# Attention score and probability matmuls on half-height operand stacks: new layout of the query and key stacks, the shift rows, the maxima order and their DMAs

A Trainium2 kernel in raw Bass, reviewed for correctness before it was run.

## The reference

~~~python
import numpy as np
import jax
import jax.numpy as jnp
def _softmax(x, axis=-1):
    return jax.nn.softmax(x, axis=axis)
def _gelu(x):
    return jax.nn.gelu(x, approximate=True)
def _silu(x):
    return jax.nn.silu(x)
def _sigmoid(x):
    return jax.nn.sigmoid(x)
def _layernorm(x, axis=-1, eps=1e-05):
    m = jnp.mean(x, axis=axis, keepdims=True)
    v = jnp.var(x, axis=axis, keepdims=True)
    return (x - m) / jnp.sqrt(v + eps)
def _scatter_add(tgt, idx, src, axis=0):
    return tgt.at[idx].add(src)
def _segment_sum(src, seg, n):
    return jax.ops.segment_sum(src, seg, n)
kernel_name = 'mk_vit_tower_d1_tok_img512_r4_fe20cc'
def setup_inputs(seed: int=0):
    np.random.seed(seed)
    _w = jnp.asarray
    def _rec_inputs():
        import jax
        import jax.numpy as jnp
        _rk = jax.random.key(seed)
        x = -0.000477451 + 1.00034 * jax.random.normal(jax.random.fold_in(_rk, 1), (8, 32, 32, 29), jnp.float32)
        return x
    x = _rec_inputs()
    def _L0_tok_setup():
        import jax, jax.numpy as jnp
        import numpy as np
        import math
        H, W_DIM, D_MODEL, B = (32, 32, 128, 128)
        F_TOTAL = 29
        SEQ_LEN = H * W_DIM
        def make_pe(seq_len: int, d_model: int) -> jnp.ndarray:
            position = np.arange(seq_len, dtype=np.float32)[:, None]
            div_term = np.exp(np.arange(0, d_model, 2, dtype=np.float32) * (-math.log(10000.0) / d_model))
            pe = np.zeros((seq_len, d_model), dtype=np.float32)
            pe[:, 0::2] = np.sin(position * div_term)
            pe[:, 1::2] = np.cos(position * div_term)
            return jnp.asarray(pe)
        key = jax.random.key(seed)
        k1, k2 = jax.random.split(key)
        state_tensor = jax.random.normal(k1, (B, H, W_DIM, F_TOTAL), dtype=jnp.float32)
        W = jax.random.normal(k2, (F_TOTAL, D_MODEL), dtype=jnp.float32) * 0.05
        return {'state_tensor': state_tensor, 'W': W}
    _L0_tok_all = _L0_tok_setup()
    _L0_tok_in = {k: v for k, v in _L0_tok_all.items() if k in ('W',)}
    del _L0_tok_all
    def _L0_attn_setup():
        import math
        import jax, jax.numpy as jnp
        import numpy as np
        B, N_COLS, CHANNELS, NUM_HEADS = (128, 128, 128, 8)
        D_HEAD = CHANNELS // NUM_HEADS
        key = jax.random.key(seed)
        ks = jax.random.split(key, 9)
        s = 1.0 / math.sqrt(CHANNELS)
        x = jax.random.normal(ks[0], (B, N_COLS, CHANNELS), dtype=jnp.float32)
        Wq = jax.random.uniform(ks[1], (CHANNELS, CHANNELS), jnp.float32, -s, s)
        bq = jax.random.uniform(ks[2], (CHANNELS,), jnp.float32, -s, s)
        Wk = jax.random.uniform(ks[3], (CHANNELS, CHANNELS), jnp.float32, -s, s)
        bk = jax.random.uniform(ks[4], (CHANNELS,), jnp.float32, -s, s)
        Wv = jax.random.uniform(ks[5], (CHANNELS, CHANNELS), jnp.float32, -s, s)
        bv = jax.random.uniform(ks[6], (CHANNELS,), jnp.float32, -s, s)
        Wo = jax.random.uniform(ks[7], (CHANNELS, CHANNELS), jnp.float32, -s, s)
        bo = jax.random.uniform(ks[8], (CHANNELS,), jnp.float32, -s, s)
        return {'x': x, 'Wq': Wq, 'bq': bq, 'Wk': Wk, 'bk': bk, 'Wv': Wv, 'bv': bv, 'Wo': Wo, 'bo': bo}
    _L0_attn_all = _L0_attn_setup()
    _L0_attn_in = {k: v for k, v in _L0_attn_all.items() if k in ('Wq', 'bq', 'Wk', 'bk', 'Wv', 'bv', 'Wo', 'bo')}
    del _L0_attn_all
    def _L0_ffn_setup():
        import jax, jax.numpy as jnp
        import numpy as np
        B, T, C = (8, 256, 128)
        H = 256
        G, EG = (2, 4)
        E = G * EG
        K = 2
        LN_EPS = 1e-05
        def _swiglu(x):
            a, b = jnp.split(x, 2, axis=-1)
            return jax.nn.silu(a) * b
        key = jax.random.key(seed)
        ks = jax.random.split(key, 8)
        n = lambda k, shape, s: jax.random.normal(k, shape, dtype=jnp.float32) * s
        return {'x': n(ks[0], (B, T, C), 1.0), 'ln_scale': jnp.ones((C,), jnp.float32), 'ln_bias': jnp.zeros((C,), jnp.float32), 'shared_in_w': n(ks[1], (2 * H, C), 0.02), 'shared_out_w': n(ks[2], (C, H), 0.02), 'shared_out_b': jnp.zeros((C,), jnp.float32), 'expert_in_w': n(ks[3], (2 * H, C), 0.02), 'expert_out_weight': n(ks[4], (E, C, H), 0.02), 'expert_out_bias': jnp.zeros((E, C), jnp.float32), 'group_gate_w': n(ks[5], (G, C), 0.02), 'expert_gate_w': n(ks[6], (E, C), 0.02), 'group_bias': jnp.zeros((G,), jnp.float32), 'expert_bias': jnp.zeros((E,), jnp.float32)}
    _L0_ffn_all = _L0_ffn_setup()
    _L0_ffn_in = {k: v for k, v in _L0_ffn_all.items() if k in ('ln_scale', 'ln_bias', 'shared_in_w', 'shared_out_w', 'shared_out_b', 'expert_in_w', 'expert_out_weight', 'expert_out_bias', 'group_gate_w', 'expert_gate_w', 'group_bias', 'expert_bias')}
    del _L0_ffn_all
    return {'x': x, 'L0_tok_W': _L0_tok_in['W'], 'L0_attn_Wq': _L0_attn_in['Wq'], 'L0_attn_bq': _L0_attn_in['bq'], 'L0_attn_Wk': _L0_attn_in['Wk'], 'L0_attn_bk': _L0_attn_in['bk'], 'L0_attn_Wv': _L0_attn_in['Wv'], 'L0_attn_bv': _L0_attn_in['bv'], 'L0_attn_Wo': _L0_attn_in['Wo'], 'L0_attn_bo': _L0_attn_in['bo'], 'L0_ffn_ln_scale': _L0_ffn_in['ln_scale'], 'L0_ffn_ln_bias': _L0_ffn_in['ln_bias'], 'L0_ffn_shared_in_w': _L0_ffn_in['shared_in_w'], 'L0_ffn_shared_out_w': _L0_ffn_in['shared_out_w'], 'L0_ffn_shared_out_b': _L0_ffn_in['shared_out_b'], 'L0_ffn_expert_in_w': _L0_ffn_in['expert_in_w'], 'L0_ffn_expert_out_weight': _L0_ffn_in['expert_out_weight'], 'L0_ffn_expert_out_bias': _L0_ffn_in['expert_out_bias'], 'L0_ffn_group_gate_w': _L0_ffn_in['group_gate_w'], 'L0_ffn_expert_gate_w': _L0_ffn_in['expert_gate_w'], 'L0_ffn_group_bias': _L0_ffn_in['group_bias'], 'L0_ffn_expert_bias': _L0_ffn_in['expert_bias']}
def reference(x, L0_tok_W, L0_attn_Wq, L0_attn_bq, L0_attn_Wk, L0_attn_bk, L0_attn_Wv, L0_attn_bv, L0_attn_Wo, L0_attn_bo, L0_ffn_ln_scale, L0_ffn_ln_bias, L0_ffn_shared_in_w, L0_ffn_shared_out_w, L0_ffn_shared_out_b, L0_ffn_expert_in_w, L0_ffn_expert_out_weight, L0_ffn_expert_out_bias, L0_ffn_group_gate_w, L0_ffn_expert_gate_w, L0_ffn_group_bias, L0_ffn_expert_bias):
    import jax
    import jax.numpy as jnp
    def _L0_tok_ref(state_tensor, W):
        import jax, jax.numpy as jnp
        import numpy as np
        import math
        H, W_DIM, D_MODEL, B = (32, 32, 128, 128)
        F_TOTAL = 29
        SEQ_LEN = H * W_DIM
        def make_pe(seq_len: int, d_model: int) -> jnp.ndarray:
            position = np.arange(seq_len, dtype=np.float32)[:, None]
            div_term = np.exp(np.arange(0, d_model, 2, dtype=np.float32) * (-math.log(10000.0) / d_model))
            pe = np.zeros((seq_len, d_model), dtype=np.float32)
            pe[:, 0::2] = np.sin(position * div_term)
            pe[:, 1::2] = np.cos(position * div_term)
            return jnp.asarray(pe)
        b, h, w, f = state_tensor.shape
        s = h * w
        x = state_tensor.reshape(b, s, f)
        emb = jnp.einsum('bsf,fd->bsd', x, W)
        pe = make_pe(s * 2, W.shape[1])[:s]
        return emb + pe[None, :, :]
    def _L0_attn_ref(x, Wq, bq, Wk, bk, Wv, bv, Wo, bo):
        import math
        import jax, jax.numpy as jnp
        import numpy as np
        B, N_COLS, CHANNELS, NUM_HEADS = (128, 128, 128, 8)
        D_HEAD = CHANNELS // NUM_HEADS
        b, n, c = x.shape
        h, d = (NUM_HEADS, D_HEAD)
        def split_heads(t):
            return t.reshape(b, n, h, d).transpose(0, 2, 1, 3)
        Q = split_heads(x @ Wq + bq)
        K = split_heads(x @ Wk + bk)
        V = split_heads(x @ Wv + bv)
        scores = jnp.einsum('bhqd,bhkd->bhqk', Q, K)
        causal = jnp.tril(jnp.ones((n, n), dtype=jnp.float32))
        mask = (1.0 - causal) * -100000.0
        attn = jax.nn.softmax((scores + mask) / math.sqrt(d), axis=-1)
        out = jnp.einsum('bhqk,bhkd->bhqd', attn, V)
        out = out.transpose(0, 2, 1, 3).reshape(b, n, c)
        return out @ Wo + bo
    def _L0_ffn_ref(x, ln_scale, ln_bias, shared_in_w, shared_out_w, shared_out_b, expert_in_w, expert_out_weight, expert_out_bias, group_gate_w, expert_gate_w, group_bias, expert_bias):
        import jax, jax.numpy as jnp
        import numpy as np
        B, T, C = (8, 256, 128)
        H = 256
        G, EG = (2, 4)
        E = G * EG
        K = 2
        LN_EPS = 1e-05
        def _swiglu(x):
            a, b = jnp.split(x, 2, axis=-1)
            return jax.nn.silu(a) * b
        Bx, Tx, Cx = x.shape
        S = Bx * Tx
        flat = x.reshape(S, Cx)
        mu = flat.mean(-1, keepdims=True)
        var = ((flat - mu) ** 2).mean(-1, keepdims=True)
        flat = (flat - mu) * jax.lax.rsqrt(var + LN_EPS) * ln_scale + ln_bias
        h_shared = _swiglu(flat @ shared_in_w.T)
        out_shared = h_shared @ shared_out_w.T + shared_out_b
        g_logits = flat @ group_gate_w.T + group_bias
        g_idx = jnp.argmax(g_logits, axis=-1)
        e_logits = (flat @ expert_gate_w.T).reshape(S, G, EG)
        e_sel = jnp.take_along_axis(e_logits, g_idx[:, None, None], axis=1)[:, 0, :]
        e_sel = e_sel + expert_bias.reshape(G, EG)[g_idx]
        e_probs = jax.nn.softmax(e_sel, axis=-1)
        topv, topi = jax.lax.top_k(e_probs, K)
        topv = topv / (topv.sum(-1, keepdims=True) + 1e-08)
        disp = g_idx[:, None] * EG + topi
        h_expert = _swiglu(flat @ expert_in_w.T)
        rows = jnp.arange(S)[:, None]
        comb = jnp.zeros((S, E), flat.dtype).at[rows, disp].add(topv)
        cnt = jnp.zeros((S, E), flat.dtype).at[rows, disp].add(1.0)
        routed = cnt @ expert_out_bias
        for e in range(E):
            routed = routed + comb[:, e:e + 1] * (h_expert @ expert_out_weight[e].T)
        return (out_shared + routed).reshape(Bx, Tx, Cx)
    h = _L0_tok_ref(x, L0_tok_W)
    h = h + _L0_attn_ref(_layernorm(h, axis=-1), L0_attn_Wq, L0_attn_bq, L0_attn_Wk, L0_attn_bk, L0_attn_Wv, L0_attn_bv, L0_attn_Wo, L0_attn_bo)
    h = h + _L0_ffn_ref(_layernorm(h, axis=-1), L0_ffn_ln_scale, L0_ffn_ln_bias, L0_ffn_shared_in_w, L0_ffn_shared_out_w, L0_ffn_shared_out_b, L0_ffn_expert_in_w, L0_ffn_expert_out_weight, L0_ffn_expert_out_bias, L0_ffn_group_gate_w, L0_ffn_expert_gate_w, L0_ffn_group_bias, L0_ffn_expert_bias)
    return h
_drawn_inputs = setup_inputs
def setup_inputs(seed=0):
    import zlib
    import numpy as np
    out = dict(_drawn_inputs(seed))
    spreads = {'L0_ffn_ln_scale': (1.0, 0.2),
     'L0_ffn_ln_bias': (0.0, 0.1),
     'L0_ffn_shared_out_b': (0.0, 0.283),
     'L0_ffn_expert_out_bias': (0.0, 0.1),
     'L0_ffn_group_bias': (0.0, 0.1),
     'L0_ffn_expert_bias': (0.0, 0.1)}
    factors = {'L0_attn_bq': 7.963,
     'L0_attn_bk': 64.0,
     'L0_ffn_shared_in_w': 5.006,
     'L0_ffn_shared_out_w': 4.85,
     'L0_ffn_expert_in_w': 7.006,
     'L0_ffn_expert_out_weight': 7.197}
    for name, (base, spread) in spreads.items():
        noise = np.random.default_rng([zlib.crc32(name.encode()), seed]).standard_normal(out[name].shape)
        drawn = base * np.exp(spread * noise) if base else spread * noise
        out[name] = jnp.asarray(drawn.astype(out[name].dtype))
    for name, factor in factors.items():
        out[name] = (out[name] * factor).astype(out[name].dtype)
    return out
~~~

## The kernel before

This version passed the check below.

Parts that the change does not touch are left out, as marked.

~~~python
from contextlib import ExitStack
import numpy as np
import concourse.bass as bass
from concourse import mybir
F32 = mybir.dt.float32
F32R = mybir.dt.float32r
ALU = mybir.AluOpType
ACT = mybir.ActivationFunctionType
AX = mybir.AxisListType
P = 128
B, S, F = 8, 1024, 29
TILES = S // P
HALF = 512
HT = HALF // P
HEADS, DH = 8, 16
G4 = 4
HID = 256
EXPERTS, GROUPS, EG = 8, 2, 4
NGATE = GROUPS + EXPERTS
GATE_W = 32
ODD = 64
STACK = ODD + 3 * DH
SHIFT = P - 2
EPS = 1e-5
MASK = -100000.0
VW = 32
UNITS = [(0, 0), (1, 0), (0, 1), (1, 1)]
SCORE_STEPS = [(u, HT * half + t, j) for u, (g, half) in enumerate(UNITS) for t in range(HT) for j in range(G4)]
PROB_STEPS = [(u, kt) for u, (g, half) in enumerate(UNITS) for kt in range(HT * (half + 1))]
NS, NP_, NU = len(SCORE_STEPS), len(PROB_STEPS), len(UNITS)
UNIT_S = NS // NU
DIAG = [k for k, (u, kt) in enumerate(PROB_STEPS) if kt >= HT * UNITS[u][1]]
UNIT_LAST = [max(k for k, (u, _) in enumerate(PROB_STEPS) if u == v) for v in range(NU)]
KEYS_USED = max(k for k, (_, kt) in enumerate(PROB_STEPS) if kt < HT)
PT_SLOTS = 2
def prob_columns(k):
    u, kt = PROB_STEPS[k]
    q0 = max(0, kt * P - UNITS[u][1] * HALF)
    return q0, min(q0, HALF - 256)
def later(i):
    return not (isinstance(i, int) and i == 0)
IN_STEPS = [(kind, c, half) for half in range(2) for kind in (1, 0) for c in range(HID // P)]
NIN = len(IN_STEPS)
FRONT_STEPS = [("emb", 0), ("turn1", 0), ("q", 0), ("k", 0), ("v", 0), ("emb", 1), ("turn1", 1), ("q", 1), ("k", 1),
               ("v", 1)]
NF = len(FRONT_STEPS)
LN_STEPS = 2
COMBINE = 3
ROUTE = 20
# ... lines 50 to 71 left out
WEAVE = (
# ... lines 73 to 79 left out
PERIOD = period(WEAVE, streams())
FIRST = sorted((st for st in PERIOD if of_next_image(st)),
               key=lambda st: (3 if st[0] == "turn" or st[0] == "score" and st[1] >= 6 else
                               2 if st in (("q", 1), ("k", 1), ("v", 1)) else 1 if st[0] == "score" else 0))
LAST_WEAVE = (
# ... lines 85 to 88 left out
LAST = period(LAST_WEAVE, {name: [st for st in stream if not of_next_image(st)] for name, stream in streams().items()})
def build(nc, x_t, tok_w, pos, wq, wk, wv, wo, bq, bk, bv, bo, ln_s, ln_b, w_in, w_shared, w_expert, w_bias,
          w_gate, b_gate, out):
    with ExitStack() as ctx:
        def sb(name, shape, dt=F32):
            return ctx.enter_context(nc.sbuf_tensor(name, shape, dt))
        def sem(name):
            return ctx.enter_context(nc.semaphore(name))
        bank = [ctx.enter_context(nc.psum_tensor(f"bank{n}", [P, HALF], F32)) for n in (4, 5, 6, 7)]
        pair = [ctx.enter_context(nc.psum_tensor(f"pair{n}", [P, 2 * HALF], F32)) for n in range(2)]
# ... lines 99 to 116 left out
        wex_l = sb("wex_l", [P, HID // P, EXPERTS * P], F32R)
        x_sb = sb("x_sb", [F, S])
        h = sb("h", [P, TILES, P])
        stats = sb("stats", [P, TILES, 6])
        mv = sb("mv", [P, TILES, 2])
        var1 = sb("var1", [P, TILES])
        rs1 = sb("rs1", [P, TILES])
        z = sb("z", [P, TILES, P])
        zt = sb("zt", [P, S])
        zt_h, zt_l = sb("zt_h", [P, S], F32R), sb("zt_l", [P, S], F32R)
        qk_h, qk_l = sb("qk_h", [P, 2, S], F32R), sb("qk_l", [P, 2, S], F32R)
        v = sb("v", [P, TILES, HEADS, VW])
        q_stack = sb("q_stack", [P, 2, HEADS, HALF], F32R)
        k_stack = sb("k_stack", [P, HEADS // 2, S], F32R)
        mx = sb("mx", [P, NS])
        mrow_h, mrow_l = sb("mrow_h", [UNIT_S, NU, P], F32R), sb("mrow_l", [UNIT_S, NU, P], F32R)
        pt = sb("pt", [P, PT_SLOTS, G4, HALF])
        wex_sb = pt[:, 0, :, :].rearrange("p (c x) q -> p c (x q)", c=HID // P)
        win_sb = pt[:, 1, 0:2, :].rearrange("p x q -> p (x q)")
        ot = sb("ot", [P, 2, S])
        qk = ot
        rec = sb("rec", [P, TILES, HEADS])
        an, ant = z, zt
        h2 = sb("h2", [P, TILES, P])
        stats2 = sb("stats2", [P, TILES, 6])
# ... lines 142 to 192 left out
        m_turned, mh_made, ml_made = sem("max_turned"), sem("mh_made"), sem("ml_made")
        m_in = [sem(f"max_in_stack_{u}") for u in range(NU)]
        st_ready, exp_done, mask_done = sem("st_ready"), sem("exp_done"), sem("mask_done")
        pv_done, pv_taken = sem("pv_done"), sem("pv_taken")
        to_ready, rec_made, an_made = sem("to_ready"), sem("rec_made"), sem("an_made")
        ant_ready, ant_made = sem("ant_ready"), sem("ant_made")
        o_ready, h2_made = sem("o_ready"), sem("h2_made")
        stat2, mv2_made, ln2_step, z2_made = sem("stat2"), sem("mv2_made"), sem("ln2_step"), sem("z2_made")
        z2t_ready, z2t_made = sem("z2t_ready"), sem("z2t_made")
        z2h_made, z2l_made = sem("z2h_made"), sem("z2l_made")
        gl_ready, route_step, eexp_done = sem("gl_ready"), sem("route_step"), sem("eexp_done")
        in_ready, tanh_done, gate_made, hid_made = sem("in_ready"), sem("tanh_done"), sem("gate_made"), sem("hid_made")
        hidh_made, hidl_made = sem("hidh_made"), sem("hidl_made")
        cnt_ready, cnt_taken = sem("cnt_ready"), sem("cnt_taken")
        shared_ready, base_made = sem("shared_ready"), sem("base_made")
        ex_ready, sela_made, sel_made, weighted, ex_step = (
            sem(n) for n in ("ex_ready", "sela_made", "sel_made", "weighted", "ex_step"))
        out_done = [sem(f"out_done_{half}") for half in range(2)]
        zeroed, ident_made = sem("zeroed"), sem("ident_made")
        stacks_zeroed = sem("stacks_zeroed")
        went_on = sem("went_on")
        out_v = out.rearrange("b (t p) c -> b p t c", p=P)
        CONSTS = 6
        def halfs(half):
            return slice(half * HALF, (half + 1) * HALF)
        def tiles(half):
            return slice(half * HT, (half + 1) * HT)
        def front_step(i, what, half):
            return i * NF + FRONT_STEPS.index((what, half)) + 1
        def slot_summed(i, q):
            return (i * TILES + q // 4 * HT - 1 + q % 4) * COMBINE
        def words(ap):
            return ap.bitcast(F32)
        def alone(eng, semaphore, value):
# ... lines 227 to 230 left out
        def _(sp):
            def load_x(i):
                sp.dma_start(x_sb[:], x_t[:, bass.ds(i * S, S)]).then_inc(x_in, 16)
            load_x(0)
            for dst, src in ((tokw_sb, tok_w), (pos_sb, pos)):
                sp.dma_start(dst[:], src).then_inc(w_in0, 16)
            for dst, src in ((wq_sb, wq), (wk_sb, wk), (bq_sb, bq), (bk_sb, bk),
                             (wv_sb, wv), (bv_sb, bv), (bo_sb, bo)):
                sp.dma_start(dst[:], src).then_inc(w_in1, 16)
            for dst, src in ((wo_sb, wo), (lns_sb, ln_s), (lnb_sb, ln_b), (win_sb, w_in), (wshared_sb, w_shared),
                             (wex_sb, w_expert), (wbias_sb, w_bias), (wgate_sb, w_gate), (bgate_sb, b_gate)):
                sp.dma_start(dst if dst is win_sb or dst is wex_sb else dst[:], src).then_inc(w_in2, 16)
            sp.wait_ge(const_made, CONSTS)
            sp.wait_ge(stacks_zeroed, 3)
            for n in range(HEADS // 2):
                sp.dma_start(words(k_stack[SHIFT:P, n, :]), words(minus1.rearrange("r c n -> r (c n)"))).then_inc(ones_in, 16)
            def stacks(i, half, w):
                if w == 0:
                    sp.wait_ge(qkh_made, i * 4 + 2 * half + 2)
                    sp.wait_ge(qkl_made, i * 4 + 2 * half + 2)
                for n, part in enumerate((qk_h, (qk_h, qk_l)[w], (qk_l, qk_h)[w])):
                    for odd in range(2):
                        to = slice(odd * ODD + n * DH, odd * ODD + (n + 1) * DH)
                        stack = k_stack[to, :, halfs(half)] if w else q_stack[to, half, odd::2, :]
                        rows = part[odd * (P // 2):(odd + 1) * (P // 2), w, halfs(half)]
                        sp.dma_start(words(stack), words(rows)).then_inc(stack_in[half], 16)
            def maxima(i, u):
                g, half = UNITS[u]
                sp.wait_ge(ml_made, i * NU + u + 1)
                for row, part in ((SHIFT, mrow_h), (SHIFT + 1, mrow_l)):
                    dst = q_stack[row:row + 1, half, g * G4:(g + 1) * G4, :]
                    sp.dma_start(words(dst), words(part[:, u, :])).then_inc(m_in[u], 16)
            def store(i, half):
                sp.wait_ge(ex_step, (i * TILES + (half + 1) * HT) * COMBINE)
                sp.dma_start(out_v[i, :, tiles(half), :], acc[:, tiles(half), :]).then_inc(out_done[half], 16)
            def stage(i, st, loads=True):
                if st[0] == "turn":
                    maxima(i, st[1])
                elif st == ("k", 0):
                    stacks(i, 0, 0)
                    if not later(i):
                        stacks(i, 0, 1)
                elif st == ("k", 1):
                    stacks(i, 1, 0)
# ... lines 275 to 281 left out
            def keys(i):
                sp.wait_ge(exp_done, i * NP_ * G4 + (KEYS_USED + 1) * G4)
                stacks(i + 1, 0, 1)
            def image(i, loads):
                for n, st in enumerate(PERIOD):
                    stage(i + of_next_image(st), st, loads)
                    if n == max(PERIOD.index(("k", 0)), PERIOD.index(("prob", KEYS_USED, G4 - 1))):
                        keys(i)
            for st in FIRST:
# ... lines 291 to 297 left out
            for half in range(2):
                sp.wait_ge(out_done[half], B * 16)
        @block.tensor
        def _(pe):
            def split_mm(dst, wh, wl, xh, xl, first=True, last=True):
                nc.tensor.matmul(dst, wh, xh, start=first, stop=False)
                nc.tensor.matmul(dst, wl, xh, start=False, stop=False)
                return nc.tensor.matmul(dst, wh, xl, start=False, stop=last)
            def front(i, kind, half):
                if kind == "emb":
# ... lines 308 to 312 left out
                    for t in range(HT):
                        mm = nc.tensor.matmul((b7, b6)[half][:, t * P:(t + 1) * P],
                                              x_sb[:, (half * HT + t) * P:(half * HT + t + 1) * P],
                                              tokw_sb[:], start=True, stop=True)
                    mm.then_inc(front_mm, 1)
                if kind == "turn1":
                    pe.wait_ge(z_made, i * TILES + (half + 1) * HT)
                    if later(i) and half == 1:
                        pe.wait_ge(z2h_made, i * 2)
                    for t in range(HT):
                        mm = nc.tensor.transpose((b7, b6)[half][:, t * P:(t + 1) * P], z[:, half * HT + t, :], ident[:])
                    mm.then_inc(front_mm, 1)
                if kind in ("q", "k"):
                    w = "qk".index(kind)
# ... lines 327 to 334 left out
                    split_mm((b6 if half and w else b7)[:], wqk_h[:, w, :], wqk_l[:, w, :], zt_h[:, halfs(half)],
                             zt_l[:, halfs(half)]).then_inc(front_mm, 1)
                if kind == "v":
                    if half:
                        pe.wait_ge(qkh_made, i * 4 + 3)
                    elif later(i):
                        pe.wait_ge(base_made, i * 2 - 1)
                    else:
                        pe.wait_ge(qkh_made, i * 4 + 2)
                    for t in range(HT):
                        mm = nc.tensor.matmul(b7[:, t * P:(t + 1) * P],
                                              zt[:, (half * HT + t) * P:(half * HT + t + 1) * P],
                                              wv_sb[:], start=True, stop=True)
                    mm.then_inc(front_mm, 1)
            def score(i, s):
                u, t, j = SCORE_STEPS[s]
                hd = UNITS[u][0] * G4 + j
                if s == 0:
                    pe.wait_ge(stack_in[0], i * 192 + 192)
                    if later(i):
                        pe.wait_ge(exp_done, i * NP_ * G4)
                if s == UNIT_S:
                    pe.wait_ge(ml_made, i * NU + 1)
                if s == 2 * UNIT_S:
                    pe.wait_ge(stack_in[1], i * 192 + 192)
                    if later(i):
                        pe.wait_ge(sel_made, i * TILES)
                if s >= 2:
                    pe.wait_ge(s_taken, i * NS + s - 1)
                n = (t + 1) * P
                dst = pair[s % 2] if t >= HT else (b4, b5)[s % 2]
                for a, b in ([(0, max(256, n))] if n <= HALF else [(0, HALF), (HALF, max(HALF + 256, n))]):
                    mm = nc.tensor.matmul(dst[:, a:b], q_stack[0:STACK, t // HT, hd, t % HT * P:(t % HT + 1) * P],
                                          k_stack[0:STACK, hd // 2, a:b], start=True, stop=True)
                mm.then_inc(s_ready, 1)
            def turn(i, u):
                if u == 2 and later(i):
                    pe.wait_ge(cnt_taken, i * 2)
                if u == 2:
                    pe.wait_ge(v_made, i * 2 + 2)
                if u == 3:
                    pe.wait_ge(ml_made, i * NU + 3)
                pe.wait_ge(s_taken, i * NS + (u + 1) * UNIT_S)
                nc.tensor.transpose((b4 if u < 2 else b7)[0:UNIT_S, 0:P], mx[:, u * UNIT_S:(u + 1) * UNIT_S],
                                    ident[:]).then_inc(m_turned, 1)
            def prob(i, k, j):
                u, kt = PROB_STEPS[k]
                g, half = UNITS[u]
                q0, c0 = prob_columns(k)
                if kt == 0 and j == 0:
                    pe.wait_ge(m_in[u], i * 32 + 32)
                if k == 0 and j == 0:
                    pe.wait_ge(ml_made, i * NU + 2)
                p = k * G4 + j
                if p >= 2:
                    pe.wait_ge(exp_done, i * NP_ * G4 + p - 1)
                hd = g * G4 + j
                nc.tensor.matmul((b4, b5)[p % 2][:, c0:HALF], k_stack[:, hd // 2, kt * P:(kt + 1) * P],
                                 q_stack[:, half, hd, c0:HALF], start=True, stop=True).then_inc(st_ready, 1)
            def weigh(i, k):
                u, kt = PROB_STEPS[k]
                g, half = UNITS[u]
                q0, _ = prob_columns(k)
                pe.wait_ge(exp_done, i * NP_ * G4 + (k + 1) * G4)
                if k in DIAG:
                    pe.wait_ge(mask_done, i * len(DIAG) + DIAG.index(k) + 1)
                if kt == 0 and u == 0:
                    pe.wait_ge(v_made, i * 2 + 2)
                    pe.wait_ge(qkh_made, i * 4 + 4)
                    if later(i):
                        pe.wait_ge(base_made, i * 2)
                if kt == 0 and u > 0:
                    pe.wait_ge(pv_taken, i * NU + u)
                for j in range(G4):
                    mm = nc.tensor.matmul(b6[32 * j:32 * j + VW, q0:HALF], v[:, kt, g * G4 + j, :],
                                          pt[:, k % PT_SLOTS, j, q0:HALF], start=(kt == 0),
                                          stop=(kt == HT * (half + 1) - 1), tile_position=(0, 32 * j))
                mm.then_inc(pv_done, 1)
            def post(i, st, more):
                kind, half = st[0], st[1]
                if kind == "to":
                    pe.wait_ge(pv_taken, i * NU + 2 * half + 2)
                    if half == 0:
# ... lines 418 to 422 left out
                    for n in range(2):
                        for m in range(2):
                            t = half * HT + 2 * n + m
                            for g in range(2):
                                to = m * 256 + g * P
                                dst = (b6, b7)[n][:, to:to + P] if half else pair[0][:, n * HALF + to:n * HALF + to + P]
                                mm = nc.tensor.transpose(dst, ot[:, g, t * P:(t + 1) * P], ident[:])
                        mm.then_inc(to_ready, 1)
                if kind == "ant":
                    pe.wait_ge(an_made, i * HT + 2 * half + 2)
                    for t in range(HT):
                        mm = nc.tensor.transpose((b6 if half else pair[1])[:, t * P:(t + 1) * P],
                                                 an[:, half * HT + t, :], ident[:])
                    mm.then_inc(ant_ready, 1)
                if kind == "oproj":
                    pe.wait_ge(ant_made, i * 2 + half + 1)
                    for t in range(HT):
                        tt = half * HT + t
                        dst = b7[:, t * P:(t + 1) * P] if half else pair[1][:, HALF + t * P:HALF + (t + 1) * P]
                        mm = nc.tensor.matmul(dst, ant[:, tt * P:(tt + 1) * P], wo_sb[:], start=True, stop=True)
                    mm.then_inc(o_ready, 1)
                if kind == "z2t":
                    pe.wait_ge(z2_made, i * TILES + (half + 1) * HT)
                    if half and more:
                        pe.wait_ge(h_made, (i + 1) * 2 + 2)
                    for t in range(HT):
                        mm = nc.tensor.transpose((b6 if half else pair[0])[:, t * P:(t + 1) * P],
                                                 z2[:, half * HT + t, :], ident[:])
                    mm.then_inc(z2t_ready, 1)
                if kind == "gates":
                    pe.wait_ge(z2t_made, i * 2 + half + 1)
                    for t in range(HT):
                        tt = half * HT + t
                        to = (0 if half else HALF) + t * GATE_W
                        mm = nc.tensor.matmul((b7 if half else pair[0])[:, to:to + GATE_W],
                                              z2t[:, tt * P:(tt + 1) * P], wgate_sb[:], start=True, stop=True)
                    mm.then_inc(gl_ready, 1)
            def forward(i, st, more):
                kind = st[0]
                if kind == "in":
# ... lines 463 to 479 left out
                    mm = split_mm(ab_pair[:, ab * HALF:(ab + 1) * HALF], win_h[:, w0:w0 + P],
                                  win_l[:, w0:w0 + P], z2t_h[:, halfs(half)], z2t_l[:, halfs(half)])
                    mm.then_inc(in_ready, 1)
                elif kind == "counts":
                    half = st[1]
# ... lines 485 to 491 left out
                    for t in range(HT):
                        mm = nc.tensor.transpose(b7[0:EXPERTS + 1, t * P:(t + 1) * P], cnt[:, half * HT + t, :], ident[:])
                    mm.then_inc(cnt_ready, 1)
                elif kind == "shared":
                    half = st[1]
# ... lines 497 to 502 left out
                    for t in range(HT):
# ... lines 504 to 507 left out
                        mm = nc.tensor.matmul(dst, cnt_t[:, tok], wbias_sb[:], start=False, stop=True)
                    mm.then_inc(shared_ready, 1)
                elif kind == "expert":
                    t, g = st[1:]
# ... lines 512 to 524 left out
                    for c in range(HID // P):
                        nc.tensor.matmul(dst, hid_h[:, c, tok], wex_h[:, c, w], start=(c == 0), stop=False)
                        nc.tensor.matmul(dst, hid_h[:, c, tok], wex_l[:, c, w], start=False, stop=False)
                        mm = nc.tensor.matmul(dst, hid_l[:, c, tok], wex_h[:, c, w], start=False,
                                              stop=(c == HID // P - 1))
                    mm.then_inc(ex_ready, 1)
            def stage(i, st, more=True):
                if st[0] == "score":
                    score(i, st[1])
# ... lines 534 to 543 left out
                elif st[0] != "combine":
                    post(i, st, more)
            def image(i):
                for st in PERIOD:
                    stage(i + of_next_image(st), st)
            pe.wait_ge(w_in0, 2 * 16)
            stage(0, FIRST[0])
            pe.wait_ge(w_in1, 7 * 16)
            pe.wait_ge(ident_made, 1)
            pe.wait_ge(wsplit_qk, 4)
            for st in FIRST[1:]:
                stage(0, st)
            pe.wait_ge(ones_in, HEADS // 2 * 16)
            pe.wait_ge(w_in2, 9 * 16)
            pe.wait_ge(wsplit_h, 2)
            pe.wait_ge(wsplit_l, 2)
            image(0)
            with pe.Fori(1, B - 1) as i:
                image(i)
            for st in LAST:
                stage(B - 1, st, False)
        @block.vector
        def _(dve):
            def front(i, kind, half):
                if kind == "emb":
# ... lines 569 to 582 left out
                if kind == "v":
                    dve.wait_ge(front_mm, front_step(i, "v", half))
                    bias = bv_sb[:].rearrange("p (h d) -> p h d", d=DH).unsqueeze(1)
                    nc.vector.tensor_tensor(v[:, tiles(half), :, 0:DH],
                                            b7[:].rearrange("p (t h d) -> p t h d", h=HEADS, d=DH),
                                            bias.to_broadcast([P, HT, HEADS, DH]), ALU.add).then_inc(v_made, 1)
            def maxima_split(i, u):
                dve.wait_ge(m_turned, i * NU + u + 1)
                src = (b4 if u < 2 else b7)[0:UNIT_S, 0:P]
                nc.vector.tensor_copy(mrow_h[:, u, :], src).then_inc(mh_made, 1)
                dve.wait_ge(mh_made, i * NU + u + 1)
                nc.vector.tensor_tensor(mrow_l[:, u, :], src, mrow_h[:, u, :].bitcast(F32),
                                        ALU.subtract).then_inc(ml_made, 1)
            def score(i, s):
                u, t, j = SCORE_STEPS[s]
                n = (t + 1) * P
                col = u * UNIT_S + j * HT + t % HT
                alone(dve, s_ready, i * NS + s + 1)
                src = (pair[s % 2] if t >= HT else (b4, b5)[s % 2])[:, 0:n]
                nc.vector.tensor_tensor_reduce(src, src, causal[:, S - n:S], 1.0, -3.0e38, ALU.add, ALU.max,
                                               mx[:, col:col + 1]).then_inc(s_taken, 1)
            def post(i, st):
                kind, half = st[0], st[1]
                if kind == "to":
                    for m in range(2):
                        n = 2 * half + m
                        dve.wait_ge(to_ready, i * HT + n + 1)
                        src = ((b6, b7)[m][:] if half else pair[0][:, m * HALF:(m + 1) * HALF]).rearrange(
                            "p (k w) -> p k w", w=VW)
                        rc = rec[:, 2 * n:2 * n + 2, :].rearrange("p t h -> p (t h)")
                        nc.vector.reciprocal(rc, src[:, :, DH]).then_inc(rec_made, 1)
                        dve.wait_ge(rec_made, i * HT + n + 1)
                        nc.vector.tensor_tensor(an[:, 2 * n:2 * n + 2, :].rearrange("p t (h d) -> p (t h) d", d=DH),
                                                src[:, :, 0:DH], rc.unsqueeze(2).to_broadcast([P, 2 * HEADS, DH]),
                                                ALU.mult).then_inc(an_made, 1)
                if kind == "oproj":
                    dve.wait_ge(hb_made, i * 2 + half + 1)
                    if later(i):
                        dve.wait_ge(out_done[half], i * 16)
                    src = b7[:] if half else pair[1][:, HALF:2 * HALF]
                    dve.wait_ge(o_ready, i * 2 + half + 1)
                    nc.vector.tensor_tensor(h2[:, tiles(half), :], src.rearrange("p (t c) -> p t c", c=P),
# ... lines 625 to 638 left out
            def route(i, half, part):
                base = (i * 2 + half) * ROUTE
                T = tiles(half)
# ... lines 642 to 741 left out
            def stage(i, st):
# ... lines 743 to 745 left out
                    maxima_split(i, st[1])
                elif of_next_image(st):
                    front(i, st[0], st[1])
                elif st[0] == "combine":
                    pass
                elif st[0] in ("in", "counts", "shared", "expert"):
                    forward(i, st)
                else:
                    post(i, st)
            def image(i):
                for st in PERIOD:
                    stage(i + of_next_image(st), st)
            nc.vector.memset(words(k_stack[:, 0:2, :]), 0.0).then_inc(stacks_zeroed, 1)
            dve.wait_ge(w_in0, 2 * 16)
            stage(0, FIRST[0])
            dve.wait_ge(w_in1, 7 * 16)
            for n, w in enumerate((wq_sb, wk_sb)):
                nc.vector.tensor_copy(wqk_h[:, n, :], w[:]).then_inc(wsplit_qk, 1)
            dve.wait_ge(wsplit_qk, 2)
            for n, w in enumerate((wq_sb, wk_sb)):
                nc.vector.tensor_tensor(wqk_l[:, n, :], w[:], wqk_h[:, n, :].bitcast(F32),
                                        ALU.subtract).then_inc(wsplit_qk, 1)
            stage(0, FIRST[1])
            nc.vector.memset(words(k_stack[:, 2:, :]), 0.0).then_inc(stacks_zeroed, 1)
            dve.wait_ge(const_made, CONSTS)
            for st in FIRST[2:]:
                stage(0, st)
            dve.wait_ge(w_in2, 9 * 16)
            image(0)
            with dve.Fori(1, B - 1) as i:
                image(i)
            for st in LAST:
                stage(B - 1, st)
        @block.scalar
        def _(act):
            def front(i, kind, half):
                if kind == "turn1":
# ... lines 783 to 785 left out
                    src = (b7, b6)[half]
                    nc.scalar.copy(zt[:, halfs(half)], src[:]).then_inc(zt_made, 1)
                    nc.scalar.copy(zt_h[:, halfs(half)], src[:]).then_inc(zth_made, 1)
                if kind in ("q", "k"):
                    w = "qk".index(kind)
                    src, bias = (b6 if half and w else b7), (bq_sb, bk_sb)[w]
                    act.wait_ge(front_mm, front_step(i, kind, half))
                    nc.scalar.activation(qk[:, w, halfs(half)], src[:], ACT.Identity,
                                         bias=bias[:, 0:1]).then_inc(qk_made, 1)
                    nc.scalar.activation(qk_h[:, w, halfs(half)], src[:], ACT.Identity,
                                         bias=bias[:, 0:1]).then_inc(qkh_made, 1)
            def take(i, u):
                g, half = UNITS[u]
                act.wait_ge(pv_done, i * NP_ + UNIT_LAST[u] + 1)
                nc.scalar.copy(ot[:, g, halfs(half)], b6[:]).then_inc(pv_taken, 1)
            def prob(i, k, j):
                u, kt = PROB_STEPS[k]
# ... lines 803 to 805 left out
                p = k * G4 + j
                act.wait_ge(st_ready, i * NP_ * G4 + p + 1)
                nc.scalar.activation(pt[:, k % PT_SLOTS, j, q0:HALF], (b4, b5)[p % 2][:, q0:HALF], ACT.Exp,
                                     scale=0.25).then_inc(exp_done, 1)
            def post(i, st):
                kind, half = st[0], st[1]
                if kind == "ant":
                    act.wait_ge(ant_ready, i * 2 + half + 1)
                    nc.scalar.copy(ant[:, halfs(half)], b6[:] if half else pair[1][:, 0:HALF]).then_inc(ant_made, 1)
                if kind == "z2t":
                    src = b6[:] if half else pair[0][:, 0:HALF]
# ... lines 817 to 885 left out
            image(0)
            with act.Fori(1, B - 1) as i:
                image(i)
            for st in LAST:
                stage(B - 1, st)
        @block.gpsimd
        def _(pool):
            nc.gpsimd.memset(half_pow[:], -0.5).then_inc(const_made, 1)
            nc.gpsimd.memset(ident[:], 0.0).then_inc(zeroed, 1)
            pool.wait_ge(zeroed, 1)
            nc.gpsimd.affine_select(out=ident[:], in_=ident[:], compare_op=ALU.not_equal, fill=1.0, base=0,
                                    pattern=[[-1, P]], channel_multiplier=1).then_inc(ident_made, 1)
            nc.gpsimd.memset(words(q_stack[:]), 0.0).then_inc(stacks_zeroed, 1)
            pool.wait_ge(const_made, 1)
            def constants():
                nc.gpsimd.memset(causal[:], 0.0).then_inc(zeroed, 1)
                nc.gpsimd.memset(tri[:], 1.0).then_inc(zeroed, 1)
                nc.gpsimd.memset(v[:], 0.0).then_inc(zeroed, 1)
                pool.wait_ge(zeroed, 4)
                nc.gpsimd.affine_select(out=causal[:, S - P:S], in_=causal[:, S - P:S], compare_op=ALU.is_ge,
                                        fill=MASK, base=0, pattern=[[-1, P]],
                                        channel_multiplier=1).then_inc(const_made, 1)
                nc.gpsimd.affine_select(out=tri[:].rearrange("p (i j) -> p i j", j=EG),
                                        in_=tri[:].rearrange("p (i j) -> p i j", j=EG), compare_op=ALU.is_gt,
                                        fill=0.0, base=0, pattern=[[1, EG], [-1, EG]],
                                        channel_multiplier=0).then_inc(const_made, 1)
                nc.gpsimd.memset(v[:, :, :, DH:DH + 1], 1.0).then_inc(const_made, 1)
                nc.gpsimd.memset(words(minus1), -1.0).then_inc(const_made, 1)
                nc.gpsimd.memset(cnt[:, :, EXPERTS:EXPERTS + 1], 1.0).then_inc(const_made, 1)
            def front(i, kind, half):
                if kind == "emb":
                    alone(pool, mv_made, i * TILES + (half + 1) * HT)
                    nc.gpsimd.tensor_scalar(var1[:, tiles(half)], mv[:, tiles(half), 1], EPS, None,
                                            ALU.add).then_inc(var_made, 1)
                    pool.wait_ge(var_made, i * 2 + half + 1)
                    nc.gpsimd.tensor_tensor(rs1[:, tiles(half)], var1[:, tiles(half)], half_pow[:, tiles(half)],
                                            ALU.pow).then_inc(rs_made, 1)
                if kind == "turn1":
                    pool.wait_ge(zth_made, i * 2 + half + 1)
                    nc.gpsimd.tensor_tensor(zt_l[:, halfs(half)], zt[:, halfs(half)], zt_h[:, halfs(half)].bitcast(F32),
                                            ALU.subtract).then_inc(ztl_made, 1)
                if kind in ("q", "k"):
                    w = "qk".index(kind)
                    pool.wait_ge(qkh_made, i * 4 + 2 * half + w + 1)
                    nc.gpsimd.tensor_tensor(qk_l[:, w, halfs(half)], qk[:, w, halfs(half)],
                                            qk_h[:, w, halfs(half)].bitcast(F32), ALU.subtract).then_inc(qkl_made, 1)
                if kind == "v":
                    pool.wait_ge(z_made, i * TILES + (half + 1) * HT)
                    nc.gpsimd.tensor_tensor(h[:, tiles(half), :], h[:, tiles(half), :],
                                            bo_sb[:].unsqueeze(1).to_broadcast([P, HT, P]), ALU.add).then_inc(hb_made, 1)
            def mask(i, k):
# ... lines 937 to 939 left out
                nc.gpsimd.affine_select(out=d, in_=d, compare_op=ALU.is_ge, fill=0.0, base=0,
                                        pattern=[[0, G4], [1, P]], channel_multiplier=-1).then_inc(mask_done, 1)
            def post(i, st):
                kind, half = st[0], st[1]
                T = tiles(half)
                if kind == "oproj":
# ... lines 946 to 948 left out
                    pool.wait_ge(ln2_step, (i * 2 + half) * LN_STEPS + 1)
                    nc.gpsimd.tensor_tensor(rs2[:, T], var2[:, T], half_pow[:, T], ALU.pow).then_inc(ln2_step, 1)
                if kind == "z2t":
                    pool.wait_ge(z2h_made, i * 2 + half + 1)
                    nc.gpsimd.tensor_tensor(z2t_l[:, halfs(half)], z2t[:, halfs(half)],
                                            words(z2t_h[:, halfs(half)]), ALU.subtract).then_inc(z2l_made, 1)
            def split_hidden(i, q):
                ex, c, half = IN_STEPS[q - 1]
# ... lines 957 to 960 left out
            def combine(i, t):
                slot, done = t % 2, (i * TILES + t) * COMBINE
                four, two = from_act[:, slot, :], from_dve[:, slot, 0:2 * P]
                pool.wait_ge(weighted, (i * TILES + t + 1) * EG)
                nc.gpsimd.tensor_tensor(two, four[:, 0:2 * P], four[:, 2 * P:4 * P], ALU.add).then_inc(ex_step, 1)
                if t % HT == 0:
                    pool.wait_ge(base_made, i * 2 + t // HT + 1)
                pool.wait_ge(ex_step, done + 1)
                nc.gpsimd.tensor_tensor(acc[:, t, :], acc[:, t, :], two[:, 0:P], ALU.add).then_inc(ex_step, 1)
                pool.wait_ge(ex_step, done + 2)
                nc.gpsimd.tensor_tensor(acc[:, t, :], acc[:, t, :], two[:, P:2 * P], ALU.add).then_inc(ex_step, 1)
            def stage(i, st):
                if st[0] == "prob":
# ... lines 974 to 991 left out
            pool.wait_ge(wsplit_h, 1)
            nc.gpsimd.tensor_tensor(win_l[:], win_sb, win_h[:].bitcast(F32), ALU.subtract).then_inc(wsplit_l, 1)
            pool.wait_ge(wsplit_h, 2)
            nc.gpsimd.tensor_tensor(wex_l[:], wex_sb, wex_h[:].bitcast(F32), ALU.subtract).then_inc(wsplit_l, 1)
            image(0)
            with pool.Fori(1, B - 1) as i:
# ... lines 998 to 1008 left out
def kernel(**inputs):
# ... lines 1010 to 1013 left out
    a = {k: _np.asarray(w) for k, w in inputs.items()}
    def rows(w):
        return _np.broadcast_to(w[None, :], (P, w.shape[0]))
    def column(w):
# ... lines 1018 to 1039 left out
    for name, w in laid.items():
        w = _np.ascontiguousarray(w)
        arrays[name] = w
        args.append(nc.dram_tensor(name, w.shape, _mybir.dt.from_np(w.dtype), kind="ExternalInput").ap())
    args.append(nc.dram_tensor("out", (B, S, P), _mybir.dt.float32, kind="ExternalOutput").ap())
# ... lines 1045 to 1048 left out
~~~

## The change

The even and odd heads of a pair sit in partitions 0 to 63 and 64 to 127 of the stacks, so each matmul can contract over its own half only. The query stack then needs one slot per head pair instead of one per head, and the zero padding with its memsets and semaphore goes away. The two shift rows move next to each half's 48 stack rows, and the row maxima are reordered so that even and odd heads form two contiguous blocks, each sent to its own half by DMA. Score matmuls contract over 48 rows and probability matmuls over 50.

~~~diff
--- before.py
+++ after.py
@@ -18,10 +18,10 @@
 EXPERTS, GROUPS, EG = 8, 2, 4
 NGATE = GROUPS + EXPERTS
 GATE_W = 32
 ODD = 64
-STACK = ODD + 3 * DH
-SHIFT = P - 2
+STACK = 3 * DH
+SHIFTED = STACK + 2
 EPS = 1e-5
 MASK = -100000.0
 VW = 32
 UNITS = [(0, 0), (1, 0), (0, 1), (1, 1)]
@@ -125,9 +125,9 @@
         zt = sb("zt", [P, S])
         zt_h, zt_l = sb("zt_h", [P, S], F32R), sb("zt_l", [P, S], F32R)
         qk_h, qk_l = sb("qk_h", [P, 2, S], F32R), sb("qk_l", [P, 2, S], F32R)
         v = sb("v", [P, TILES, HEADS, VW])
-        q_stack = sb("q_stack", [P, 2, HEADS, HALF], F32R)
+        q_stack = sb("q_stack", [P, 2, HEADS // 2, HALF], F32R)
         k_stack = sb("k_stack", [P, HEADS // 2, S], F32R)
         mx = sb("mx", [P, NS])
         mrow_h, mrow_l = sb("mrow_h", [UNIT_S, NU, P], F32R), sb("mrow_l", [UNIT_S, NU, P], F32R)
         pt = sb("pt", [P, PT_SLOTS, G4, HALF])
@@ -208,9 +208,8 @@
         ex_ready, sela_made, sel_made, weighted, ex_step = (
             sem(n) for n in ("ex_ready", "sela_made", "sel_made", "weighted", "ex_step"))
         out_done = [sem(f"out_done_{half}") for half in range(2)]
         zeroed, ident_made = sem("zeroed"), sem("ident_made")
-        stacks_zeroed = sem("stacks_zeroed")
         went_on = sem("went_on")
         out_v = out.rearrange("b (t p) c -> b p t c", p=P)
         CONSTS = 6
         def halfs(half):
@@ -240,27 +239,32 @@
             for dst, src in ((wo_sb, wo), (lns_sb, ln_s), (lnb_sb, ln_b), (win_sb, w_in), (wshared_sb, w_shared),
                              (wex_sb, w_expert), (wbias_sb, w_bias), (wgate_sb, w_gate), (bgate_sb, b_gate)):
                 sp.dma_start(dst if dst is win_sb or dst is wex_sb else dst[:], src).then_inc(w_in2, 16)
             sp.wait_ge(const_made, CONSTS)
-            sp.wait_ge(stacks_zeroed, 3)
-            for n in range(HEADS // 2):
-                sp.dma_start(words(k_stack[SHIFT:P, n, :]), words(minus1.rearrange("r c n -> r (c n)"))).then_inc(ones_in, 16)
+            for odd in range(2):
+                for n in range(HEADS // 2):
+                    rows = slice(odd * ODD + STACK, odd * ODD + SHIFTED)
+                    sp.dma_start(words(k_stack[rows, n, :]),
+                                 words(minus1.rearrange("r c n -> r (c n)"))).then_inc(ones_in, 16)
             def stacks(i, half, w):
                 if w == 0:
                     sp.wait_ge(qkh_made, i * 4 + 2 * half + 2)
                     sp.wait_ge(qkl_made, i * 4 + 2 * half + 2)
                 for n, part in enumerate((qk_h, (qk_h, qk_l)[w], (qk_l, qk_h)[w])):
                     for odd in range(2):
                         to = slice(odd * ODD + n * DH, odd * ODD + (n + 1) * DH)
-                        stack = k_stack[to, :, halfs(half)] if w else q_stack[to, half, odd::2, :]
+                        stack = k_stack[to, :, halfs(half)] if w else q_stack[to, half, :, :]
                         rows = part[odd * (P // 2):(odd + 1) * (P // 2), w, halfs(half)]
                         sp.dma_start(words(stack), words(rows)).then_inc(stack_in[half], 16)
             def maxima(i, u):
                 g, half = UNITS[u]
                 sp.wait_ge(ml_made, i * NU + u + 1)
-                for row, part in ((SHIFT, mrow_h), (SHIFT + 1, mrow_l)):
-                    dst = q_stack[row:row + 1, half, g * G4:(g + 1) * G4, :]
-                    sp.dma_start(words(dst), words(part[:, u, :])).then_inc(m_in[u], 16)
+                for odd in range(2):
+                    for n, part in enumerate((mrow_h, mrow_l)):
+                        row = odd * ODD + STACK + n
+                        dst = q_stack[row:row + 1, half, g * 2:(g + 1) * 2, :]
+                        rows = part[odd * (UNIT_S // 2):(odd + 1) * (UNIT_S // 2), u, :]
+                        sp.dma_start(words(dst), words(rows)).then_inc(m_in[u], 16)
             def store(i, half):
                 sp.wait_ge(ex_step, (i * TILES + (half + 1) * HT) * COMBINE)
                 sp.dma_start(out_v[i, :, tiles(half), :], acc[:, tiles(half), :]).then_inc(out_done[half], 16)
             def stage(i, st, loads=True):
@@ -362,11 +366,12 @@
                 if s >= 2:
                     pe.wait_ge(s_taken, i * NS + s - 1)
                 n = (t + 1) * P
                 dst = pair[s % 2] if t >= HT else (b4, b5)[s % 2]
+                rows = slice(hd % 2 * ODD, hd % 2 * ODD + STACK)
                 for a, b in ([(0, max(256, n))] if n <= HALF else [(0, HALF), (HALF, max(HALF + 256, n))]):
-                    mm = nc.tensor.matmul(dst[:, a:b], q_stack[0:STACK, t // HT, hd, t % HT * P:(t % HT + 1) * P],
-                                          k_stack[0:STACK, hd // 2, a:b], start=True, stop=True)
+                    mm = nc.tensor.matmul(dst[:, a:b], q_stack[rows, t // HT, hd // 2, t % HT * P:(t % HT + 1) * P],
+                                          k_stack[rows, hd // 2, a:b], start=True, stop=True)
                 mm.then_inc(s_ready, 1)
             def turn(i, u):
                 if u == 2 and later(i):
                     pe.wait_ge(cnt_taken, i * 2)
@@ -381,17 +386,18 @@
                 u, kt = PROB_STEPS[k]
                 g, half = UNITS[u]
                 q0, c0 = prob_columns(k)
                 if kt == 0 and j == 0:
-                    pe.wait_ge(m_in[u], i * 32 + 32)
+                    pe.wait_ge(m_in[u], i * 64 + 64)
                 if k == 0 and j == 0:
                     pe.wait_ge(ml_made, i * NU + 2)
                 p = k * G4 + j
                 if p >= 2:
                     pe.wait_ge(exp_done, i * NP_ * G4 + p - 1)
                 hd = g * G4 + j
-                nc.tensor.matmul((b4, b5)[p % 2][:, c0:HALF], k_stack[:, hd // 2, kt * P:(kt + 1) * P],
-                                 q_stack[:, half, hd, c0:HALF], start=True, stop=True).then_inc(st_ready, 1)
+                rows = slice(hd % 2 * ODD, hd % 2 * ODD + SHIFTED)
+                nc.tensor.matmul((b4, b5)[p % 2][:, c0:HALF], k_stack[rows, hd // 2, kt * P:(kt + 1) * P],
+                                 q_stack[rows, half, hd // 2, c0:HALF], start=True, stop=True).then_inc(st_ready, 1)
             def weigh(i, k):
                 u, kt = PROB_STEPS[k]
                 g, half = UNITS[u]
                 q0, _ = prob_columns(k)
@@ -552,9 +558,9 @@
             pe.wait_ge(ident_made, 1)
             pe.wait_ge(wsplit_qk, 4)
             for st in FIRST[1:]:
                 stage(0, st)
-            pe.wait_ge(ones_in, HEADS // 2 * 16)
+            pe.wait_ge(ones_in, HEADS * 16)
             pe.wait_ge(w_in2, 9 * 16)
             pe.wait_ge(wsplit_h, 2)
             pe.wait_ge(wsplit_l, 2)
             image(0)
@@ -595,9 +601,9 @@
                                         ALU.subtract).then_inc(ml_made, 1)
             def score(i, s):
                 u, t, j = SCORE_STEPS[s]
                 n = (t + 1) * P
-                col = u * UNIT_S + j * HT + t % HT
+                col = u * UNIT_S + (j % 2 * 2 + j // 2) * HT + t % HT
                 alone(dve, s_ready, i * NS + s + 1)
                 src = (pair[s % 2] if t >= HT else (b4, b5)[s % 2])[:, 0:n]
                 nc.vector.tensor_tensor_reduce(src, src, causal[:, S - n:S], 1.0, -3.0e38, ALU.add, ALU.max,
                                                mx[:, col:col + 1]).then_inc(s_taken, 1)
@@ -754,9 +760,8 @@
                     post(i, st)
             def image(i):
                 for st in PERIOD:
                     stage(i + of_next_image(st), st)
-            nc.vector.memset(words(k_stack[:, 0:2, :]), 0.0).then_inc(stacks_zeroed, 1)
             dve.wait_ge(w_in0, 2 * 16)
             stage(0, FIRST[0])
             dve.wait_ge(w_in1, 7 * 16)
             for n, w in enumerate((wq_sb, wk_sb)):
@@ -765,9 +770,8 @@
             for n, w in enumerate((wq_sb, wk_sb)):
                 nc.vector.tensor_tensor(wqk_l[:, n, :], w[:], wqk_h[:, n, :].bitcast(F32),
                                         ALU.subtract).then_inc(wsplit_qk, 1)
             stage(0, FIRST[1])
-            nc.vector.memset(words(k_stack[:, 2:, :]), 0.0).then_inc(stacks_zeroed, 1)
             dve.wait_ge(const_made, CONSTS)
             for st in FIRST[2:]:
                 stage(0, st)
             dve.wait_ge(w_in2, 9 * 16)
@@ -894,9 +898,8 @@
             nc.gpsimd.memset(ident[:], 0.0).then_inc(zeroed, 1)
             pool.wait_ge(zeroed, 1)
             nc.gpsimd.affine_select(out=ident[:], in_=ident[:], compare_op=ALU.not_equal, fill=1.0, base=0,
                                     pattern=[[-1, P]], channel_multiplier=1).then_inc(ident_made, 1)
-            nc.gpsimd.memset(words(q_stack[:]), 0.0).then_inc(stacks_zeroed, 1)
             pool.wait_ge(const_made, 1)
             def constants():
                 nc.gpsimd.memset(causal[:], 0.0).then_inc(zeroed, 1)
                 nc.gpsimd.memset(tri[:], 1.0).then_inc(zeroed, 1)
~~~

## The check

The check is the build for the chip, then a run in the instruction-level simulator with its race detector on. The run must end, and the outputs must be finite and agree with the reference within bounds. The ways it can end:

A. it passes
B. a data race: two accesses to the same memory (SBUF, PSUM or DRAM) that nothing orders, a PSUM bank conflict among them
C. a semaphore race: a wait that different increments can meet, or an increment or clear that is not ordered with a wait and can change what the wait sees
D. deadlock or hang: instructions wait on each other for ever, whether the build finds the cycle, the simulator stops, or the run times out
E. NaN or inf turns up in an output or on the way
F. wrong values: finite, but they differ from the reference by more than the check allows
G. a read of memory that was never written or still holds another tile's data, or an access out of bounds
H. the build refuses the kernel: no space, an operand or instruction that the hardware rules do not allow, or a check of the builder such as low-precision accumulation
I. the chip stops the program with an error

## The review, before the run

**Uninitialised reads.** The memsets of `q_stack` and `k_stack` are gone, so every row read must now be written by DMA.
- Scores read `hd % 2 * ODD` to `+ STACK`, which is rows 0–47 or 64–111. `stacks` fills exactly these with three parts of 16 rows per half.
- Probabilities read 50 rows. Rows 48, 49, 112 and 113 come from the `minus1` DMAs in `k_stack` and from `maxima` in `q_stack`.
- Rows 50–63 and 114–127 are never read. The key columns read by `max(256, n)` stay inside the half that `stack_in` covers.

**Layout of the query stack.** `q_stack[to, half, :, :]` is [16, 4, 512] against a [64, 512] source, the same pairing as the old `odd::2` and as the key side. Source row 4d+p still goes to row d of pair p, and `hd // 2` picks that pair for both operands. The dropped products were zeros, so the sums do not change.

**Maxima order.** The new column is `(j % 2 * 2 + j // 2) * HT + t % HT`.
- j = 0, 2, 1, 3 start at columns 0, 4, 8, 12, so all 16 columns are written before `turn`.
- Transposed rows 0–7 are j = 0, 2 and rows 8–15 are j = 1, 3.
- `part[odd * 8:(odd + 1) * 8, u, :]` holds 1024 values for `q_stack[row, half, 2g:2g+2, :]`, also 1024. Row 4p+t lands at pair 2g+p, query tile t. This is correct.

**Counts.**
- `m_in[u]`: 2 odd × 2 parts × 16 = 64 per image, and the wait is `i * 64 + 64`. Image i+1 cannot add early: its scores wait for all of image i's `exp_done`, after the probabilities that waited on `m_in`.
- `ones_in`: 8 DMAs × 16 = 128 = `HEADS * 16`.
- `stack_in`: still 12 × 16 = 192 per half and image.
- `stacks_zeroed`: its definition, three increments and one wait all go. `const_made` still reaches 6 and `zeroed` still reaches 4.

**Ordering without `stacks_zeroed`.** That wait ordered the shift and stack DMAs behind the memsets, which no longer exist. SP still waits for `const_made` before reading `minus1`, and for `qkh_made`, `qkl_made` and `ml_made` before the others. Scores issued in `FIRST` before the `ones_in` wait read rows 0–47 and 64–111, disjoint from the shift rows. The visible users of the stacks touch subsets of the old rows, so no new write-after-read pair appears. `mrow_h` and `mrow_l` are rewritten only after `turn` of the next image, which PE issues after passing `m_in`.

**PSUM banks under row tiling.** Even and odd heads now use different row tiles, which can overlap. The Trainium skill's PSUM page says two row tiles writing one bank and quadrant together collide.
- Each `t` has four `j`, so s % 2 = j % 2 = hd % 2. Even heads always write `b4`/`pair[0]`, odd heads `b5`/`pair[1]`.
- The same holds for p = 4k + j in `prob`.
- The reuse waits `s_taken >= i * NS + s - 1` and `exp_done` p − 1 are kept.
- `turn` into `b4` waits for every score of the unit to be taken, and `prob` waits for `ml_made`.

**Operand rules: the place of least trust.** The matmuls start at partition 64 and give no `tile_position`, while `weigh` gives one. They are also float32r. Both operands start at the same partition, 0 or 64, and 48 or 50 rows fit a 64-row tile. The output starts at partition 0 with 128 columns. The Trainium skill's TensorE page takes the row tile from the operands' start partition and lists 64 as legal. `weigh` differs in placing outputs at 32, 64 and 96. A restriction on float32r with a partial row group would be the one surprise, and nothing visible states one.

**Names and space.** `SHIFT` is gone and no visible line uses it. `q_stack` shrinks from 32 to 16 KiB per partition.

**Numerics.** The split parts, the shift of −1 × max and the `scale=0.25` are unchanged.

Chances: A 86%, B 3%, C 1%, D 1%, E 1%, F 2%, G 1%, H 4%, I 1%.

Forecast: A

## The result

The version passed the check. It also gave the right result on a Trainium2 chip.

## Which parts matter

Each of these was run through the same check:

- the change without its part at lines 385 to 393 (from `pe.wait_ge(m_in[u], i * 32 + 32)`) of the kernel before: was refused by the build ("IndexError: index 4 for dimension 2 is out of range [0, 4) for [128, 2, 4, 512]. Note bass does not support negative indexing. /   line 565, in _: image(0) /   line 553, in image: stage(i + of_next_image(st), st)")

## Why

**Rows read and rows written.** With the memsets gone, each matmul must read only rows that a DMA fills.
- `STACK = 3 * DH` is 48. The three parts in `stacks` go to `odd * ODD + n * DH`, which fills rows 0–47 and 64–111 and nothing else.
- Scores read `slice(hd % 2 * ODD, hd % 2 * ODD + STACK)`, exactly those rows.
- Probabilities read up to `SHIFTED`, two rows more. Those are rows 48, 49, 112 and 113, filled by the `minus1` DMAs in `k_stack` and by `maxima` in `q_stack`.

Using `SHIFTED` in the score matmul would have been a small slip with a large effect. The first image's scores would read shift rows that the maxima have not filled yet, and later images would read old ones (not run). The `STACK` bound also keeps any score in `FIRST` apart from the `minus1` DMAs, since PE waits for `ones_in` only after `FIRST`. Against `maxima` there is a second guard: it writes a unit's slots after that unit's scores are taken, and the next image's scores wait for `exp_done`.

**One slot per pair.** `q_stack` has four slots, so both matmuls must index it with `hd // 2`. The run that kept the old `prob` lines shows the tie: the old `hd` index reaches 4 and the build refuses it. An index that stayed in range but named the wrong pair would build. Here `stacks` lays source row 4d+p of each 64-row half into row d of slot p, for queries and keys alike, so one slot holds the same head on both sides.

**Counts.** `maxima` now issues four DMAs, and 4 × 16 = 64 matches `i * 64 + 64`. Leaving 32 there would let `prob` start with half of the expected increments in (not run alone; the refused run stopped at its index first). `ones_in` gets 2 × 4 × 16 = 128, which is `HEADS * 16`. `stack_in` stays at 12 × 16 = 192 per half and image.

**Reuse across images.** Score 0 of a later image waits for `exp_done` at `i * NP_ * G4`, that is, for every exponential of the images before. Each of those followed a `prob` that had passed `m_in`. So neither the shift rows nor `mrow_h` and `mrow_l` are rewritten while still in use.

**Banks.** Even heads use rows from 0 and odd heads rows from 64, and two such matmuls may overlap. Step parity equals head parity, in `s % 2` as in `p % 2`, so even heads write `b4` or `pair[0]` and odd heads `b5` or `pair[1]`. Scores and probabilities agree on this, so among them `b4` and `b5` each see only one row tile. The waits on `s_taken` and `exp_done` still free a bank before it is used again.

**Order of the maxima.** `(j % 2 * 2 + j // 2) * HT` puts j = 0, 2, 1, 3 at columns 0, 4, 8, 12. Rows 0–7 of the turned block are then the even heads, and `odd * (UNIT_S // 2)` cuts at the right place.

**What is not settled.** The pass does not prove the order of the maxima. The subtracted maximum is the same for all keys of a query, and `an` is divided by the sum of the same exponentials. Another head's maximum would cancel unless the exponentials overflow or underflow. The index arithmetic shows the order right; no run isolates it. The score rows, the `m_in` count and the shift rows were not run apart either, and the left-out lines of `stage` and `WEAVE` cannot be checked here.

## On a chip

A simulator pass alone might leave open whether overlapping matmuls on row tiles 0 and 64 ever meet in one bank on silicon; "PSUM — Partial Sum Buffer" in the Trainium skill says such a meeting raises an error or gives silently wrong sums. The parity of `s % 2` and `p % 2` keeps these matmuls in different banks, and the run on a Trainium2 chip gave the right result. That chip run also answers, for these shapes, the doubt about float32r operands that start at partition 64.

## The review in hindsight

The forecast was right. Two steps decided it: matching the 48 and 50 rows each matmul reads with the rows the DMAs write, and working the four `m_in` DMAs out to 64.

One sentence is not accurate: "The visible users of the stacks touch subsets of the old rows, so no new write-after-read pair appears." The `minus1` and `maxima` DMAs moved from rows 126 and 127 to rows 48, 49, 112 and 113. The old score matmul read rows 0 to 111, so 48 and 49 lay inside its range. The conclusion still holds: the new `STACK` bound in `score` leaves the shift rows out of every score's range, and `maxima` is also ordered with the scores of its own slots by `ml_made` and `exp_done`. The review draws the row argument for the scores in `FIRST` but does not name `maxima` there.

It also calls the order of the maxima correct, which the indices support, without noting that the softmax would cancel many mistakes there. The doubt about float32r on a partial row group was fair, and the chip run closed it.

## What to carry to other kernels

When zero padding and its memset are removed, list the rows each matmul reads and find a write for every one, separately for each contraction length. When a buffer loses slots, change every index into it and recount every DMA semaphore; here an old index was refused by the build only because it left the range. When matmuls move onto separate row tiles, check that two that can overlap never share a PSUM bank and quadrant.
